# A change to a kernel

A Trainium2 kernel in raw Bass. Each change is traced through the code before it is run; then its result is given, and at the end why.

## The inputs

The reference program's inputs, by name, type and shape:

~~~text
L0_attn_Z_in: float32 [4, 256, 256]
L0_attn_A_l: float32 [32, 32]
L0_attn_r_l: float32 [1]
L0_attn_B_l: float32 [32, 32]
L0_attn_C_l: float32 [32, 32]
L0_ffn_rn_pre1: float32 [256]
L0_ffn_rn_pre2: float32 [256]
L0_ffn_rn_post1: float32 [256]
L0_ffn_rn_post2: float32 [256]
L0_ffn_rn_post: float32 [256]
L0_ffn_w_gate: float32 [256, 1024]
L0_ffn_w_up: float32 [256, 1024]
L0_ffn_w_down: float32 [1024, 256]
L0_ffn_router_w: float32 [256, 8]
L0_ffn_router_scale: float32 [256]
L0_ffn_per_expert_scale: float32 [8]
L0_ffn_we_gate: float32 [8, 256, 128]
L0_ffn_we_up: float32 [8, 256, 128]
L0_ffn_we_down: float32 [8, 128, 256]
L1_attn_w_dkv: float32 [128, 256]
L1_attn_w_q: float32 [256, 256]
L1_attn_w_uk: float32 [256, 128]
L1_attn_w_uv: float32 [256, 128]
L1_attn_w_o: float32 [256, 256]
L1_ffn_wg: float32 [256, 8]
L1_ffn_w1: float32 [8, 128, 256]
L1_ffn_w2: float32 [8, 256, 128]
~~~

## The kernel

This version passes the check below. Parts that the changes do not touch are left out, as marked.

~~~python
from collections import namedtuple
from contextlib import ExitStack
import concourse.bass as bass
from concourse import mybir
F32 = mybir.dt.float32
F32R = mybir.dt.float32r
U32 = mybir.dt.uint32
ALU = mybir.AluOpType
ACT = mybir.ActivationFunctionType
AX = mybir.AxisListType
P = 128
D = 256
TOKENS = 1024
TILES = TOKENS // P
BT = 4
BLK = BT * P
KC = D // P
E = 8
J0 = 8
U0 = J0 + E
U1 = E
LN_EPS = 1e-5
RMS_EPS = 1e-6
ROOT = float(D) ** -0.5
SA = 32
HEADS = 16
HD = D // HEADS
SLOT = 32
SEQ = 256
LAG = 2
STAGES = ["ffn0", "attn0", "ffn0", "ffn1", "attn1", "ffn1"]
WA = 2 * D + 2 * P + D + D + 2 * D
W_Q, W_C, W_K, W_V, W_O = 0, 2 * D, 3 * D, 4 * D, 5 * D
ROWS = 3 * HD
STEP = 64
Stage = namedtuple("Stage", "s kind p k before after d0 d1")
FAR = 3.0e38
NA = 3
N_SETUP = 6
def program(nc, x_in, w0, w1, wr, pre, posts, att0, r0, ident_in, cap_in, iota_in, wa, sel_in, bias_in, out,
            stages=STAGES):
    with ExitStack() as ctx:
        def sb(name, shape, dt=F32):
            return ctx.enter_context(nc.sbuf_tensor(name, shape, dt))
        def sem(name):
            return ctx.enter_context(nc.semaphore(name))
        ps = ctx.enter_context(nc.psum_tensor("ps", [P, 8, 512], F32))
# ... lines 48 to 53 left out
        NST = 2
# ... lines 55 to 69 left out
        comb = sb("comb", [P, BT, D])
        tmp = sb("tmp", [P, BT, D])
        sq = sb("sq", [P, BT, D], mybir.dt.bfloat16)
        bn = sb("bn", [P, BT, 6])
        mv = sb("mv", [P, BT, 2])
        zs = sb("zs", [P, BT])
        zs_e = sb("zs_e", [P, BT])
        half = sb("half", [P, BT])
        ssq = sb("ssq", [P, 3, BT])
        ssq_e = sb("ssq_e", [P, 3, BT])
        rinv = sb("rinv", [P, 3, BT])
        small = sb("small", [SA, BLK])
        lgt = small[0:E, :]
        pxs = small[:, :].rearrange("p (s d) -> p s d", s=2)
        lg = sb("lg", [P, BT, E])
        mx = sb("mx", [P, BT, 8])
        mi = sb("mi", [P, BT, 8], U32)
        mif = sb("mif", [P, BT, 8])
        lsh = sb("lsh", [P, BT, E])
        lex = sb("lex", [P, BT, E])
        eq = sb("eq", [P, BT, E, 4])
        selm = sb("selm", [P, BT, E])
        em = sb("em", [P, BT, E])
        esum = sb("esum", [P, BT])
        erec = sb("erec", [P, BT])
        gs = sb("gs", [P, BT, E])
        gs1 = sb("gs1", [P, BT, E])
        aff = sb("aff", [P, 2, BT, E])
        a0 = sb("a0", [SA, 3 * SA])
        r0c = sb("r0c", [P, 1])
        m0 = sb("m0", [P, 2, P])
        pt = sb("pt", [SA, SA])
        macc1 = gel[:, :, :].rearrange("p s (t d) -> p (s t) d", d=D)
        mt = gel[:, :, :].rearrange("p s (c d) -> p s c d", c=2)
        att = act32[:, :, :].rearrange("p s (c d) -> p s c d", c=2)
        with ExitStack() as first:
            def sb0(name, shape, dt=F32R):
                return first.enter_context(nc.sbuf_tensor(name, shape, dt))
            w0u_h = sb0("w0u_h", [P, U0, KC, 2, P])
            w0u_l = sb0("w0u_l", [P, U0, KC, 2, P])
            w0d_h = sb0("w0d_h", [P, U0, D])
            w0d_l = sb0("w0d_l", [P, U0, D])
        wa_h = sb("wa_h", [P, WA], F32R)
        wa_l = sb("wa_l", [P, WA], F32R)
        sel = sb("sel", [P, 4, 4, P], F32R)
        bias = sb("bias", [P, 3 * P])
        ch = sb("ch", [P, BLK], F32R)
        cl = sb("cl", [P, BLK], F32R)
        qh = sb("qh", [P, 2, BLK], F32R)
        ql = sb("ql", [P, 2, BLK], F32R)
        kh, kl = ah, al
        qs = sb("qs", [P, HEADS // 2, BLK], F32R)
        ks = sb("ks", [P, HEADS // 2, BLK], F32R)
        va = sb("va", [P, BT, HEADS, SLOT])
        pb = sb("pb", [P, 3, 3 * P])
        pbt = sb("pbt", [P, 2, 4, 3 * P])
        wa_raw = va[:, :, :, :].rearrange("p t h s -> p (t h s)")[:, 0:WA]
        sel_raw = pbt[:, :, :, :].rearrange("p g j q -> p (g j q)")[:, 0:16 * P]
        ot = [b[:, :, :].rearrange("p s (g q) -> p (s g) q", q=SEQ) for b in (gel, act32)]
        on = comb[:, 0:2, :]
        oth = sb("oth", [P, 2, KC, P], F32R)
        otl = sb("otl", [P, 2, KC, P], F32R)
        mark = sb("mark", [P, 1])
        nmin = sb("nmin", [P, 4, 2])
        rec = sb("rec", [P, 2, HEADS])
        x_in_s = [sem(f"x_loaded{b}") for b in range(2)]
        ident_s = sem("ident_loaded")
        pre_s = sem("pre_weights_loaded")
        const_s = sem("consts_loaded")
        stage_s = [sem(f"stage_loaded{i}") for i in range(NST)]
        out_s = sem("out_stored")
        setup_pool = sem("setup_pool")
        wr_split = sem("router_split")
        w_hi = sem("weights_hi")
        w_lo = sem("weights_lo")
        bn_s = sem("ln_stats")
        mv_s = sem("ln_mean_var")
        zse_s = sem("ln_var_eps")
        zs_s = sem("ln_scale")
        z_s = sem("z_ready")
        zt_s = sem("zt_ready")
        zh_s = sem("zh_ready")
        zl_s = sem("zl_ready")
        gu_s = sem("gate_up_ready")
        gelu_s = sem("gelu_ready")
        prod_s = sem("prod_ready")
        ah_s = sem("act_hi_ready")
        al_s = sem("act_lo_ready")
        down_s = sem("down_ready")
        acc_s = sem("moe_accumulated")
        h1_s = sem("hidden1_ready")
        ah1_s = sem("hidden1_hi_ready")
        al1_s = sem("hidden1_lo_ready")
        down1_s = sem("down1_ready")
        lgt_ps_s = sem("logits_t_in_psum")
        lgt_s = sem("logits_t_ready")
        lg_ps_s = sem("logits_in_psum")
        tk = sem("topk_steps")
        lsh_s = sem("logits_shifted")
        lex_s = sem("logits_exp")
        dsq_s = sem("dense_squares")
        msq_s = sem("moe_squares")
        csq_s = sem("sum_squares")
        rms_e_s = sem("rms_eps_added")
        rd_s = sem("dense_rms_ready")
        rm_s = sem("moe_rms_ready")
        rc_s = sem("sum_rms_ready")
        dn_s = sem("dense_normed")
        mn_s = sem("moe_normed")
# ... lines 179 to 198 left out
        qh_s = sem("q_hi")
        ql_s = sem("q_lo")
        c_ps = sem("ckv_in_psum")
        ch_s = sem("ckv_hi")
        cl_s = sem("ckv_lo")
        k_ps = sem("k_in_psum")
        kh_s = sem("k_hi")
        kl_s = sem("k_lo")
        v_ps = sem("v_in_psum")
        v_s = sem("v_ready")
        st_ps = sem("stack_in_psum")
        sta_s = sem("stack_by_act")
        std_s = sem("stack_by_dve")
        s_ps = sem("scores_in_psum")
        sm_s = sem("scores_biased")
        exp_s = sem("probs_ready")
        t_ps = sem("probs_t_in_psum")
        ptd_s = sem("probs_t_by_dve")
        pta_s = sem("probs_t_by_act")
        pv_ps = sem("pv_in_psum")
        ot_s = sem("out_t_ready")
        ob_ps = sem("out_back_in_psum")
        rec_s = sem("softmax_reciprocal")
        on_s = sem("out_normed")
        o2_ps = sem("out_normed_t_in_psum")
        oth_s = sem("out_hi")
        otl_s = sem("out_lo")
        y_ps = sem("attn1_out_in_psum")
        yt_s = sem("attn1_tile_added")
        block = ctx.enter_context(nc.Block())
        plan, blocks = [], {"ffn0": 0, "ffn1": 0, "attn0": 0, "attn1": 0}
        for s, kind in enumerate(stages):
            plan.append(Stage(s, kind, 2 * s, blocks[kind] * (2 if kind == "attn0" else 1),
                              stages[s - 1] if s else None, stages[s + 1] if s + 1 < len(stages) else None,
                              blocks["ffn0"], blocks["ffn1"]))
            blocks[kind] += 2
        f0, norms = blocks["ffn0"], 2 * len(stages)
        routed = {}
        for st in plan:
            if st.kind.startswith("ffn"):
                for b in range(2):
                    routed[st.kind, st.k + b] = len(routed)
        def zt_count(p):
            return sum(1 for st in plan if st.kind != "attn0" for b in range(2) if st.p + b <= p)
        def units(st, b, kind):
            return {"ffn0": U0, "ffn1": U1}[kind] * ({"ffn0": st.d0, "ffn1": st.d1}[kind] + b * (st.kind == kind))
        def before(st, b):
            return st.kind if b else st.before
        blocks_before_attn1 = [st.d1 for st in plan if st.kind == "attn1"][0] if "attn1" in stages else 0
        def prepare_at(st, b):
            return 5 if b == 0 else 4
        last_ffn0 = max(st.s for st in plan if st.kind == "ffn0")
        WL = 4
        TK = 11
        by_act = (1, 3)
        def copied(hd):
            mine = [j for j in range(4) if (j in by_act) == (hd % 4 in by_act)]
            return pta_s if hd % 4 in by_act else ptd_s, len(mine) * (hd // 4) + mine.index(hd % 4) + 1
        def turn_bank(hd):
            return (3, 4, 6)[hd % 3]
        def out_bank(n, t):
            return 5 if t and n % 2 else 7
        @block.sync
        def _(sp):
            def load_x(b):
                sp.dma_start(x[:, BT * b:BT * (b + 1), :],
                             x_in[BLK * b:BLK * (b + 1), :].rearrange("(t p) d -> p t d", p=P)).then_inc(x_in_s[b], 16)
            load_x(0)
            for u in range(U0 + U1):
                if u >= NST:
                    sp.wait_ge(w_lo, u - NST + 1)
                src, n = (w0[u], 3 * D) if u < U0 else (w1[u - U0], 2 * D)
                sp.dma_start(stage[:, u % NST, 0:n], src).then_inc(stage_s[u % NST], 16)
                if u == NST - 1:
                    load_x(1)
            if "attn1" in stages:
                for b in range(2):
                    sp.wait_ge(x_s[b], last_ffn0 + 1)
                sp.dma_start(wa_raw, wa).then_inc(wa_s, 16)
                sp.dma_start(sel_raw, sel_in.rearrange("p a b c -> p (a b c)")).then_inc(sel_in_s, 16)
                sp.dma_start(bias[:, :], bias_in).then_inc(sel_in_s, 16)
            for b in range(2):
                sp.wait_ge(x_s[b], len(stages))
                sp.dma_start(out[BLK * b:BLK * (b + 1), :].rearrange("(t p) d -> p t d", p=P),
                             x[:, BT * b:BT * (b + 1), :]).then_inc(out_s, 16)
            sp.wait_ge(out_s, 32)
        @block.gpsimd
        def _(pool):
            nc.gpsimd.memset(half[:, :], -0.5).then_inc(setup_pool, 1)
            nc.gpsimd.memset(wr_h[:, :, :, :].bitcast(F32), 0.0).then_inc(setup_pool, 1)
            nc.gpsimd.memset(wr_l[:, :, :, :].bitcast(F32), 0.0).then_inc(setup_pool, 1)
            pool.wait_ge(setup_pool, 1)
            state = {"rms": 0}
            def ln_scale(p):
                if p >= norms:
                    return
                kind = stages[p // 2]
                if kind == "ffn0":
                    mul, add = 1.0 + RMS_EPS, RMS_EPS * LN_EPS
                else:
                    mul, add = 1.0, LN_EPS
                pool.wait_ge(mv_s, p + 1)
                if p:
                    pool.wait_ge(zs_s, p)
                nc.gpsimd.tensor_scalar(zs_e[:, :], mv[:, :, 1], mul, add, ALU.mult, ALU.add).then_inc(zse_s, 1)
                pool.wait_ge(zse_s, p + 1)
                if p:
                    pool.wait_ge(z_s, p)
                nc.gpsimd.tensor_tensor(zs[:, :], zs_e[:, :], half[:, :], ALU.pow).then_inc(zs_s, 1)
            def rms(i, squares, ready, fb, mul, add):
                pool.wait_ge(squares, fb + 1)
                nc.gpsimd.tensor_scalar(ssq_e[:, i, :], ssq[:, i, :], mul, add, ALU.mult, ALU.add).then_inc(rms_e_s, 1)
                state["rms"] += 1
                pool.wait_ge(rms_e_s, state["rms"])
                nc.gpsimd.tensor_tensor(rinv[:, i, :], ssq_e[:, i, :], half[:, :], ALU.pow).then_inc(ready, 1)
            def moe_rms(fb):
                rms(1, msq_s, rm_s, fb, 1.0 / D, RMS_EPS)
            def sum_rms(fb):
                rms(2, csq_s, rc_s, fb, 4.0 / D, 4.0 * RMS_EPS)
# ... lines 318 to 340 left out
            for st in plan:
                for b in range(2):
# ... lines 343 to 346 left out
                    if st.kind == "ffn0":
                        rms(0, dsq_s, rd_s, st.k + b, 1.0 / D, RMS_EPS)
                    if st.kind == "ffn0" and not (b and st.after == "ffn1"):
                        moe_rms(st.k + b)
                        sum_rms(st.k + b)
# ... lines 352 to 357 left out
        def _(pe):
            def split3(o, lh, ll, rh, rl, start, stop, **kw):
                pe.matmul(o, lh, rh, start=start, stop=False, **kw)
                pe.matmul(o, ll, rh, start=False, stop=False, **kw)
                return pe.matmul(o, lh, rl, start=False, stop=stop, **kw)
            def transposes(p):
                pe.wait_ge(z_s, p + 1)
                if p == 0:
                    pe.wait_ge(ident_s, 16)
                for kc in range(KC):
                    for t in range(BT):
                        mm = pe.transpose(ps[:, kc, t * P:(t + 1) * P], z2[:, p % 2, t, kc * P:(kc + 1) * P],
                                          ident[:, :])
                mm.then_inc(zt_s, 1)
            def logits_t(which, bank, first):
                if first:
                    pe.wait_ge(wr_split, 1)
                for kc in range(KC):
                    mm = split3(ps[:, bank, :], wr_h[:, which, kc, :], wr_l[:, which, kc, :],
                                zh[:, kc, :], zl[:, kc, :], kc == 0, kc == KC - 1)
                mm.then_inc(lgt_ps_s, 1)
            def logits(bank, n):
                pe.wait_ge(lgt_s, n + 1)
                for t in range(BT):
                    mm = pe.transpose(ps[:, bank, t * E:(t + 1) * E], lgt[:, t * P:(t + 1) * P], ident[0:E, 0:E])
                mm.then_inc(lg_ps_s, 1)
            def left_downs(st, b):
                if before(st, b) == "ffn0":
                    for i in (LAG, 1):
                        down0(units(st, b, "ffn0") - i)
                if before(st, b) == "ffn1":
                    for i in (LAG, 1):
                        down1(units(st, b, "ffn1") - i)
            def block_start(st, b):
                if before(st, b) == "ffn0":
                    pe.wait_ge(prod_s, units(st, b, "ffn0") - 1)
                if before(st, b) == "ffn1":
                    pe.wait_ge(ah1_s, units(st, b, "ffn1"))
                if before(st, b) != "attn1":
                    transposes(st.p + b)
                left_downs(st, b)
            def split_ready(p):
                pe.wait_ge(zh_s, zt_count(p))
                pe.wait_ge(zl_s, zt_count(p))
# ... lines 402 to 452 left out
            def ffn1(st):
                k = st.k
                for b in range(2):
                    for c in range(U1):
                        n, fb = U1 * (k + b) + c, k + b
                        last_out = before(st, b) == "attn1"
                        if c == 0:
# ... lines 460 to 466 left out
                            if fb:
                                pe.wait_ge(tk, TK * routed["ffn1", fb - 1] + 1)
                            logits_t(1, 3, not f0)
                            if last_out:
                                out_turn(3, 0)
# ... lines 472 to 488 left out
            def down1(n):
                c, slot = n % U1, (U0 * f0 + n) % NA
                pe.wait_ge(al1_s, n + 1)
                if f0 or n >= 2:
                    pe.wait_ge(acc_s, E * f0 + n - 1)
                if "attn1" in stages and n == U1 * 2:
                    pe.wait_ge(yt_s, 8)
                for t in range(BT):
                    mm = split3(ps[:, 6 - 2 * (n % 2) + t // 2, (t % 2) * D:(t % 2 + 1) * D],
                                ah[:, slot, t * P:(t + 1) * P], al[:, slot, t * P:(t + 1) * P],
                                w1_h[:, c, D:], w1_l[:, c, D:], True, True)
                mm.then_inc(down1_s, 1)
            def attn1(st):
                p = st.p
                for b in range(2):
                    block_start(st, b)
                    if b:
                        out_back(1, 0)
                        out_back(1, 1)
                    pe.wait_ge(wal_s, WL)
                    pe.wait_ge(sel_s, 1)
                    split_ready(p + b)
                    for m in range(2):
                        for kc in range(KC):
                            w = W_Q + kc * D + m * P
                            mm = split3(ps[:, 2 + m, :], wa_h[:, w:w + P], wa_l[:, w:w + P], zh[:, kc, :], zl[:, kc, :],
                                        kc == 0, kc == KC - 1)
                        mm.then_inc(q_ps, 1)
                        if b:
                            for t in range(2):
                                (out_project if m else out_turn)(1, t)
                    for kc in range(KC):
                        w = W_C + kc * P
                        mm = split3(ps[:, 0, :], wa_h[:, w:w + P], wa_l[:, w:w + P], zh[:, kc, :], zl[:, kc, :],
                                    kc == 0, kc == KC - 1)
                    mm.then_inc(c_ps, 1)
                    for s in range(4):
                        stack(b, s)
                    pe.wait_ge(ch_s, b + 1)
                    pe.wait_ge(cl_s, b + 1)
                    if b:
                        pe.wait_ge(yt_s, 4)
                    for m in range(2):
                        w = W_K + m * P
                        split3(ps[:, 5 + m, :], wa_h[:, w:w + P], wa_l[:, w:w + P], ch[:, :], cl[:, :], True, True)\
                            .then_inc(k_ps, 1)
                    for t in range(BT):
                        mm = split3(ps[:, 7 * (1 - t // 2), (t % 2) * D:(t % 2 + 1) * D], ch[:, t * P:(t + 1) * P],
                                    cl[:, t * P:(t + 1) * P], wa_h[:, W_V:W_V + D], wa_l[:, W_V:W_V + D], True, True)
                    mm.then_inc(v_ps, 1)
                    for s in range(4, HEADS):
                        stack(b, s)
                    pe.wait_ge(sta_s, 8 * (b + 1))
                    pe.wait_ge(std_s, 8 * (b + 1))
                    pe.wait_ge(v_s, b + 1)
                    for hb in range(2 * HEADS):
                        hd = 2 * HEADS * b + hb
                        scores(hd)
                        if hb >= 2:
                            probs_turn(hd - 2)
                        if hb % 4 == 3 and hb >= 7:
                            pv(hd // 4 - 1)
                        for i, (at, step) in enumerate(zip((5, 7, 10, 12, 14), 2 * (out_back, out_turn, out_project))):
                            if hb == HEADS + at:
                                step(2 * b, i // 3)
                    probs_turn(2 * HEADS * (b + 1) - 2)
                    probs_turn(2 * HEADS * (b + 1) - 1)
                    out_project(2 * b, 1)
                    if b == 0 or st.after:
                        transposes(p + b + 1)
                    pv(8 * (b + 1) - 1)
                if st.after != "ffn1":
                    for step in (out_back, out_turn, out_project):
                        step(3, 0)
                        step(3, 1)
            def stack(b, s):
                half, i = divmod(s, HEADS // 2)
                m, pair = divmod(i, 4)
                if half == 0:
                    pe.wait_ge(qh_s, 2 * b + m + 1)
                    pe.wait_ge(ql_s, 2 * b + m + 1)
                else:
                    pe.wait_ge(kh_s, 2 * b + m + 1)
                    pe.wait_ge(kl_s, 2 * b + m + 1)
                if s == 2:
                    pe.wait_ge(ql_s, 2 * b + 2)
                if s == 3 and b == 0:
                    pe.wait_ge(acc_s, E * f0 + U1 * blocks_before_attn1)
                if s >= 4:
                    done = (HEADS * b + s - 4) // 2 + 1
                    pe.wait_ge(std_s if s % 2 else sta_s, done)
                hi, lo = (qh, ql) if half == 0 else (kh, kl)
                pe.matmul(ps[:, 1 + s % 4, :], sel[:, 2 * half, pair, :], hi[:, m, :], start=True, stop=False)
                pe.matmul(ps[:, 1 + s % 4, :], sel[:, 2 * half + 1, pair, :], lo[:, m, :], start=False, stop=True)\
                  .then_inc(st_ps, 1)
            def scores(hd):
                t0, h = (hd // HEADS % 2) * SEQ, hd % HEADS
                r0, r1 = STEP * (h % 2), STEP * (h % 2) + ROWS
                if hd >= 3:
                    pe.wait_ge(exp_s, hd - 2)
                pe.matmul(ps[:, hd % 3, 0:P], qs[r0:r1, h // 2, t0:t0 + P], ks[r0:r1, h // 2, t0:t0 + P],
                          start=True, stop=True)
                pe.matmul(ps[:, hd % 3, P:3 * P], qs[r0:r1, h // 2, t0 + P:t0 + 2 * P],
                          ks[r0:r1, h // 2, t0:t0 + 2 * P], start=True, stop=True).then_inc(s_ps, 1)
            def probs_turn(hd):
                pe.wait_ge(exp_s, hd + 1)
                if hd >= 3:
                    pe.wait_ge(*copied(hd - 3))
                for c in range(3):
                    mm = pe.transpose(ps[:, turn_bank(hd), c * P:(c + 1) * P], pb[:, hd % 3, c * P:(c + 1) * P],
                                      ident[:, :])
                mm.then_inc(t_ps, 1)
            def pv(g):
                n, gi = divmod(g, 4)
                for j in (2, 3):
                    pe.wait_ge(*copied(4 * g + j))
                if g >= 2:
                    pe.wait_ge(ot_s, g - 1)
                for c in range(2):
                    for j in range(4):
                        o = ps[SLOT * j:SLOT * (j + 1), 5, g % 2 * SEQ + c * P:(g % 2 + 1) * SEQ]
                        mm = pe.matmul(o, va[:, 2 * (n % 2) + c, 4 * gi + j, :],
                                       pbt[:, g % 2, j, c * SEQ:SEQ + c * P], start=c == 0, stop=c == 1,
                                       skip_group_check=True, tile_position=(0, SLOT * j))
                mm.then_inc(pv_ps, 1)
            def out_back(n, t):
                pe.wait_ge(ot_s, 4 * (n + 1))
                if n:
                    pe.wait_ge(yt_s, 2 * n + t * (1 - n % 2))
                elif t:
                    pe.wait_ge(yt_s, 1)
                else:
                    pe.wait_ge(v_s, 1)
                for g in range(4):
                    mm = pe.transpose(ps[:, out_bank(n, t), g * P:(g + 1) * P], ot[n % 2][:, g, t * P:(t + 1) * P],
                                      ident[:, :])
                mm.then_inc(ob_ps, 1)
            def out_turn(n, t):
                pe.wait_ge(on_s, 2 * n + t + 1)
                for kc in range(KC):
                    mm = pe.transpose(ps[:, out_bank(n, t), kc * P:(kc + 1) * P], on[:, t, kc * P:(kc + 1) * P],
                                      ident[:, :])
                mm.then_inc(o2_ps, 1)
            def out_project(n, t):
                pe.wait_ge(oth_s, 2 * n + t + 1)
                pe.wait_ge(otl_s, 2 * n + t + 1)
                for kc in range(KC):
                    w = W_O + kc * D
                    mm = split3(ps[:, out_bank(n, t), 0:D], oth[:, t, kc, :], otl[:, t, kc, :],
                                wa_h[:, w:w + D], wa_l[:, w:w + D], kc == 0, kc == KC - 1)
                mm.then_inc(y_ps, 1)
            def attn0(st):
                p, k = st.p, st.k
                left_downs(st, 0)
                pe.wait_ge(prod_s, U0 * st.d0)
                for b in range(2):
                    z = z2[:, (p + b) % 2, :, :]
                    pe.wait_ge(z_s, p + b + 1)
                    pe.wait_ge(a0_set, 3)
                    if b:
                        pe.wait_ge(mt_s, k + 2)
                        pe.wait_ge(px_s, k + 2)
                    for i in range(2):
                        for c in range(2):
                            for t in range(2):
                                pe.matmul(ps[:, i, c * D + t * P:c * D + (t + 1) * P],
                                          z[:, 2 * i + t, c * P:(c + 1) * P], m0[:, t, :], start=True, stop=True)
                        pe.matmul(ps[0:SA, 2 + i, 0:D], pt[:, :], z[0:SA, 2 * i, :], start=True, stop=True)\
                          .then_inc(mt_ps_s, 1)
                    if b:
                        pe.wait_ge(att_s, k + 2)
                    else:
# ... lines 661 to 689 left out
        def _(act):
            def weights_hi(u):
                act.wait_ge(stage_s[u % NST], 16 * (u // NST + 1))
                raw = stage[:, u % NST, :]
                if u < U0:
                    if u == 0:
                        act.wait_ge(pre_s, 16)
                    for kc in range(KC):
                        nc.scalar.activation(w0u_h[:, u, kc, :, :], raw[:, kc * D:(kc + 1) * D], ACT.Copy,
                                             scale=pre_c[:, int(u >= J0), kc:kc + 1])
                    nc.scalar.activation(w0d_h[:, u, :], raw[:, 2 * D:3 * D], ACT.Copy).then_inc(w_hi, 1)
                else:
                    nc.scalar.activation(w1_h[:, u - U0, :], raw[:, 0:2 * D], ACT.Copy).then_inc(w_hi, 1)
            def z_hi(p):
                act.wait_ge(zt_s, zt_count(p))
                for kc in range(KC):
                    a = nc.scalar.activation(zh[:, kc, :], ps[:, kc, :], ACT.Copy)
                a.then_inc(zh_s, 1)
            def squares(i, src, wait, before, done, fb):
                act.wait_ge(*wait)
                if before[1]:
                    act.wait_ge(*before)
                for t in range(BT):
                    a = nc.scalar.activation(sq[:, t, :], src(t), ACT.Square, accum_out=ssq[:, i, t:t + 1])
                a.then_inc(done, 1)
            def logits_t_out(n, bank):
                act.wait_ge(lgt_ps_s, n + 1)
                nc.scalar.activation(lgt, ps[0:E, bank, :], ACT.Copy).then_inc(lgt_s, 1)
            def exps(n):
                act.wait_ge(lsh_s, n + 1)
                nc.scalar.activation(lex[:, :, :], lsh[:, :, :], ACT.Exp).then_inc(lex_s, 1)
            def gelu(n):
                act.wait_ge(gu_s, n + 1)
                if n >= 2:
                    act.wait_ge(prod_s, n - 1)
                nc.scalar.activation(gel[:, n % 2, :], ps[:, 2 * (n % 2), :], ACT.Gelu_apprx_tanh).then_inc(gelu_s, 1)
            def act_hi(n):
                act.wait_ge(prod_s, n + 1)
                if n >= NA:
                    act.wait_ge(down_s, n - NA + 1)
                nc.scalar.activation(ah[:, n % NA, :], act32[:, n % 2, :], ACT.Copy).then_inc(ah_s, 1)
            def moe_squares(fb):
                squares(1, lambda t: macc[:, t, :], (acc_s, E * (fb + 1)), (dsq_s, fb + 1), msq_s, fb)
            def sum_squares(fb):
                squares(2, lambda t: comb[:, t, :], (comb_s, fb + 1), (msq_s, fb + 1), csq_s, fb)
            def left_hi(st, b):
                if before(st, b) == "ffn0":
                    act_hi(units(st, b, "ffn0") - 1)
# ... lines 738 to 775 left out
                            left_hi(st, b)
                            if before(st, b) != "attn1":
                                z_hi(p + b)
                            if before(st, b) == "attn1":
                                out_hi(3, 0)
                                out_hi(3, 1)
                            logits_t_out(routed["ffn1", fb], 3)
                        act.wait_ge(h1_s, n + 1)
                        if n >= NA:
                            act.wait_ge(down1_s, n - NA + 1)
                        if n >= 2:
                            act.wait_ge(al1_s, n - 1)
                        elif n == 0 and f0:
                            act.wait_ge(al_s, U0 * f0)
                        if c == 0 and before(st, b) == "attn1":
                            act.wait_ge(ob_ps, 8)
                        nc.scalar.activation(act32[:, n % 2, :], ps[:, n % 3, :], ACT.Relu)
                        nc.scalar.activation(ah[:, (U0 * f0 + n) % NA, :], ps[:, n % 3, :], ACT.Relu).then_inc(ah1_s, 1)
                        if c == 2:
                            exps(routed["ffn1", fb])
                        if before(st, b) == "ffn0" and c == 1:
                            moe_squares(f0 - 1)
                        if before(st, b) == "ffn0" and c == 4:
                            sum_squares(f0 - 1)
                        if fb == 1 and c == 2 and "attn1" in stages:
                            act.wait_ge(wa_s, 16)
                            nc.scalar.activation(wa_h[:, :], wa_raw, ACT.Copy).then_inc(wah_s, 1)
                        if fb == 1 and c == 4 and "attn1" in stages:
                            act.wait_ge(sel_in_s, 32)
                            nc.scalar.activation(sel[:, :, :, :].rearrange("p a b c -> p (a b c)"), sel_raw,
                                                 ACT.Copy).then_inc(sel_s, 1)
            def attn1(st):
                p = st.p
                for b in range(2):
                    if b == 0:
                        z_hi(p)
                    for m in range(2):
                        act.wait_ge(q_ps, 2 * b + m + 1)
                        nc.scalar.activation(qh[:, m, :], ps[:, 2 + m, :], ACT.Copy, scale=-(HD ** -0.5))\
                          .then_inc(qh_s, 1)
                        if b and m == 0:
                            out_hi(1, 0)
                            out_hi(1, 1)
                    act.wait_ge(c_ps, b + 1)
                    nc.scalar.activation(ch[:, :], ps[:, 0, :], ACT.Copy).then_inc(ch_s, 1)
                    for m in range(2):
                        act.wait_ge(k_ps, 2 * b + m + 1)
                        nc.scalar.activation(kh[:, m, :], ps[:, 5 + m, :], ACT.Copy).then_inc(kh_s, 1)
                    for s in range(0, HEADS, 2):
                        act.wait_ge(st_ps, HEADS * b + s + 1)
                        dst = (qs if s < HEADS // 2 else ks)[:, s % (HEADS // 2), :]
                        nc.scalar.activation(dst, ps[:, 1 + s % 4, :], ACT.Copy).then_inc(sta_s, 1)
                    for hb in range(2 * HEADS):
                        hd = 2 * HEADS * b + hb
                        if hb == HEADS + 8:
                            out_hi(2 * b, 0)
                        if hb == HEADS + 15:
                            out_hi(2 * b, 1)
                        act.wait_ge(sm_s, hd + 1)
                        if hd >= 3:
                            act.wait_ge(t_ps, hd - 2)
                        nc.scalar.activation(pb[:, hd % 3, 0:P], ps[:, hd % 3, 0:P], ACT.Exp,
                                             bias=nmin[:, hd % 4, 0:1], scale=-1.0)
                        nc.scalar.activation(pb[:, hd % 3, P:3 * P], ps[:, hd % 3, P:3 * P], ACT.Exp,
                                             bias=nmin[:, hd % 4, 1:2], scale=-1.0).then_inc(exp_s, 1)
                        if hb >= 3 and (hd - 3) % 4 in by_act:
                            probs_t(hd - 3)
                        if hb % 4 == 0 and hb >= 8:
                            out_t(hd // 4 - 2)
                    out_t(8 * (b + 1) - 2)
                    for i in (3, 2, 1):
                        if (4 - i) in by_act:
                            probs_t(2 * HEADS * (b + 1) - i)
                    if b == 0 or st.after:
                        z_hi(p + b + 1)
                    out_t(8 * (b + 1) - 1)
                if st.after != "ffn1":
                    out_hi(3, 0)
                    out_hi(3, 1)
            def probs_t(hd):
                act.wait_ge(t_ps, hd + 1)
                if hd >= 8:
                    act.wait_ge(pv_ps, hd // 4 - 1)
                nc.scalar.activation(pbt[:, hd // 4 % 2, hd % 4, :], ps[:, turn_bank(hd), 0:3 * P], ACT.Copy)\
                  .then_inc(pta_s, 1)
            def out_t(g):
                act.wait_ge(pv_ps, g + 1)
                if g >= 8:
                    act.wait_ge(ob_ps, 2 * (g // 4 - 1))
                nc.scalar.activation(ot[g // 4 % 2][:, g % 4, :], ps[:, 5, g % 2 * SEQ:(g % 2 + 1) * SEQ], ACT.Copy).then_inc(ot_s, 1)
            def out_hi(n, t):
                act.wait_ge(o2_ps, 2 * n + t + 1)
                nc.scalar.activation(oth[:, t, :, :].rearrange("p c q -> p (c q)"), ps[:, out_bank(n, t), 0:D], ACT.Copy)\
                  .then_inc(oth_s, 1)
            def attn0(st):
                k = st.k
                left_hi(st, 0)
                moe_squares(st.d0 - 1)
                for b in range(2):
                    for i in range(2):
                        n = k + 2 * b + i
                        act.wait_ge(mt_ps_s, n + 1)
                        if b:
                            act.wait_ge(o0_s, n - 1)
                        elif i == 0:
                            act.wait_ge(prod_s, U0 * st.d0)
                        nc.scalar.activation(mt[:, i, :, :], ps[:, i, :], ACT.Copy).then_inc(mt_s, 1)
                    for i in range(2):
                        n = k + 2 * b + i
                        act.wait_ge(sc_ps_s, n + 1)
                        if n == k:
                            act.wait_ge(al_s, U0 * st.d0)
                        nc.scalar.activation(att[:, i, :, :], ps[:, 4 + i, :], ACT.Relu).then_inc(att_s, 1)
                    if b == 0:
                        sum_squares(st.d0 - 1)
                if st.after:
                    z_hi(st.p + 2)
            act.dma_start(pre_c[:, :, :], pre).then_inc(pre_s, 16)
            act.dma_start(ident[:, :], ident_in).then_inc(ident_s, 16)
            act.dma_start(wr_raw[:, :, :, :], wr).then_inc(const_s, 16)
            act.dma_start(a0[:, :], att0).then_inc(const_s, 16)
            act.dma_start(r0c[:, :], r0.partition_broadcast(P)).then_inc(const_s, 16)
            act.dma_start(cap_c[:, :], cap_in).then_inc(const_s, 16)
            act.dma_start(iota_b[:, :], iota_in.partition_broadcast(P)).then_inc(const_s, 16)
            act.dma_start(post_b[:, :], posts.partition_broadcast(P)).then_inc(const_s, 16)
            if "ffn0" in stages:
                weights_hi(0)
            for st in plan:
                {"ffn0": ffn0, "ffn1": ffn1, "attn0": attn0, "attn1": attn1}[st.kind](st)
        @block.vector
        def _(dve):
            steps = {"tk": 0}
            step = sem("setup_dve")
            V = nc.vector
# ... lines 910 to 923 left out
            def router_weights():
                dve.wait_ge(const_s, 16 * N_SETUP)
                dve.wait_ge(pre_s, 16)
                dve.wait_ge(setup_pool, 3)
                for kc in range(KC):
                    V.tensor_scalar(wr_raw[:, 0, kc, :], wr_raw[:, 0, kc, :], pre_c[:, 2, kc:kc + 1], ROOT,
                                    ALU.mult, ALU.mult).then_inc(step, 1)
                dve.wait_ge(step, KC)
                V.tensor_copy(wr_h[:, :, :, 0:E], wr_raw[:, :, :, :]).then_inc(step, 1)
                dve.wait_ge(step, 1 + KC)
                V.tensor_tensor(wr_l[:, :, :, 0:E], wr_raw[:, :, :, :], wr_h[:, :, :, 0:E].bitcast(F32),
                                ALU.subtract).then_inc(wr_split, 1)
# ... lines 936 to 964 left out
            def z_lo(p):
                dve.wait_ge(zh_s, zt_count(p))
                for kc in range(KC):
                    i = V.tensor_tensor(zl[:, kc, :], ps[:, kc, :], zh[:, kc, :].bitcast(F32), ALU.subtract)
                i.then_inc(zl_s, 1)
            def tstep(i):
                i.then_inc(tk, 1)
                steps["tk"] += 1
            def tdone():
                dve.wait_ge(tk, steps["tk"])
# ... lines 975 to 1033 left out
            def acc0(n):
                fb, c = divmod(n, U0)
                if c < J0:
                    return
                e = c - J0
                if e == 0 and fb:
                    dve.wait_ge(mn_s, fb)
                accumulate(macc, down_s, n + 1, E * fb + e, e, 6 if e % 2 == 0 else 4, fb % 2,
                           TK * (routed["ffn0", fb] + 1))
            def product(n):
                dve.wait_ge(gelu_s, n + 1)
                if n >= 2:
                    dve.wait_ge(ah_s, n - 1)
                    dve.wait_ge(al_s, n - 1)
                V.tensor_tensor(act32[:, n % 2, :], gel[:, n % 2, :], ps[:, 2 * (n % 2) + 1, :], ALU.mult)\
                 .then_inc(prod_s, 1)
            def act_lo(n):
                dve.wait_ge(ah_s, n + 1)
                if n >= NA:
                    dve.wait_ge(down_s, n - NA + 1)
                V.tensor_tensor(al[:, n % NA, :], act32[:, n % 2, :], ah[:, n % NA, :].bitcast(F32), ALU.subtract)\
                 .then_inc(al_s, 1)
            def dense_norm(fb):
                dve.wait_ge(rd_s, fb + 1)
                if fb:
                    dve.wait_ge(fin_s, fb)
                for t in range(BT):
                    i = V.scalar_tensor_tensor(comb[:, t, :], ps[:, 4 + t // 2, (t % 2) * D:(t % 2 + 1) * D],
                                               rinv[:, 0, t:t + 1], post_b[:, 0:D], ALU.mult, ALU.mult)
                i.then_inc(dn_s, 1)
            def moe_norm(fb):
                dve.wait_ge(rm_s, fb + 1)
                dve.wait_ge(dn_s, fb + 1)
                if fb:
                    dve.wait_ge(x_s[(fb - 1) % 2], x_count(fb - 1))
                for t in range(BT):
                    i = V.scalar_tensor_tensor(tmp[:, t, :], macc[:, t, :], rinv[:, 1, t:t + 1],
                                               post_b[:, D:2 * D], ALU.mult, ALU.mult)
                i.then_inc(mn_s, 1)
                dve.wait_ge(mn_s, fb + 1)
                V.tensor_tensor(comb[:, :, :], comb[:, :, :], tmp[:, :, :], ALU.add).then_inc(comb_s, 1)
            def finish0(fb, b):
                dve.wait_ge(rc_s, fb + 1)
                dve.wait_ge(comb_s, fb + 1)
                for t in range(BT):
                    i = V.scalar_tensor_tensor(tmp[:, t, :], comb[:, t, :], rinv[:, 2, t:t + 1],
                                               post_b[:, 2 * D:3 * D], ALU.mult, ALU.mult)
                i.then_inc(fin_s, 1)
                dve.wait_ge(fin_s, fb + 1)
                xb = x[:, BT * b:BT * (b + 1), :]
                V.tensor_tensor(xb, xb, tmp[:, :, :], ALU.add).then_inc(x_s[b], 1)
            def x_count(fb):
                return [st.s for st in plan if st.kind == "ffn0" and st.k == fb // 2 * 2][0] + 1
            def left_lo(st, b):
                left_acc(st, b, 3)
                if before(st, b) == "ffn0":
                    act_lo(units(st, b, "ffn0") - 1)
            def left_acc(st, b, i):
                if before(st, b) == "ffn0":
                    acc0(units(st, b, "ffn0") - i)
                if before(st, b) == "ffn1":
                    acc1(units(st, b, "ffn1") - i)
            def prepare(p, part):
                if p < norms:
                    (normalise if part else ln_stats)(p)
# ... lines 1099 to 1178 left out
            def stage_of(fb):
                return [st.s for st in plan if st.kind == "ffn1" and st.k == fb // 2 * 2][0]
# ... lines 1181 to 1185 left out
                elif e == 0 and f0:
                    dve.wait_ge(prod_s, U0 * f0)
                if e == 0 and fb == 2 and "attn1" in stages:
                    dve.wait_ge(ob_ps, 6)
                accumulate(macc1, down1_s, n + 1, E * f0 + n, e, 6 - 2 * (n % 2), b, TK * (routed["ffn1", fb] + 1))
                if e == E - 1:
                    dve.wait_ge(acc_s, E * f0 + n + 1)
                    xb = x[:, BT * b:BT * (b + 1), :]
                    V.scalar_tensor_tensor(xb, macc1[:, :, :], 0.5, xb, ALU.mult, ALU.add).then_inc(x_s[b], 1)
            def attn1(st):
                p = st.p
                for b in range(2):
                    left_acc(st, b, 3)
                    z_lo(p + b)
                    if b:
                        out_norm(1, 0)
                        out_norm(1, 1)
                    for m in range(2):
                        dve.wait_ge(qh_s, 2 * b + m + 1)
                        V.scalar_tensor_tensor(ql[:, m, :], ps[:, 2 + m, :], -(HD ** -0.5), qh[:, m, :].bitcast(F32),
                                               ALU.mult, ALU.subtract).then_inc(ql_s, 1)
                        if b:
                            for t in range(2):
                                if m:
                                    out_add(p, 1, t)
                                else:
                                    out_lo(1, t)
                        else:
                            left_acc(st, b, 2 - m)
                    dve.wait_ge(ch_s, b + 1)
                    V.tensor_tensor(cl[:, :], ps[:, 0, :], ch[:, :].bitcast(F32), ALU.subtract).then_inc(cl_s, 1)
                    for s in (1, 3):
                        stack_out(b, s)
                    for m in range(2):
                        dve.wait_ge(kh_s, 2 * b + m + 1)
                        V.tensor_tensor(kl[:, m, :], ps[:, 5 + m, :], kh[:, m, :].bitcast(F32), ALU.subtract)\
                         .then_inc(kl_s, 1)
                    dve.wait_ge(v_ps, b + 1)
                    dve.wait_ge(wal_s, WL + 2)
                    for t in range(BT):
                        v = ps[:, 7 * (1 - t // 2), (t % 2) * D:(t % 2 + 1) * D].rearrange("p (h d) -> p h d", d=HD)
                        i = V.tensor_copy(va[:, t, :, 0:HD], v)
                    i.then_inc(v_s, 1)
                    for s in range(5, HEADS, 2):
                        stack_out(b, s)
                    for hb in range(2 * HEADS):
                        hd = 2 * HEADS * b + hb
                        if hb in (HEADS + 6, HEADS + 13):
                            out_norm(2 * b, hb // (HEADS + 13))
                        if hb == HEADS + 9:
                            out_lo(2 * b, 0)
                        if hb == HEADS + 11:
                            out_add(p, 2 * b, 0)
                        bias_min(hd)
                        if hb >= 3 and (hd - 3) % 4 not in by_act:
                            probs_t(hd - 3)
                        if hb == 6 or hb == 10:
                            prepare(p + b + 1, hb // 8)
                    for i in (3, 2, 1):
                        if (4 - i) not in by_act:
                            probs_t(2 * HEADS * (b + 1) - i)
                    out_lo(2 * b, 1)
                    out_add(p, 2 * b, 1)
                if st.after != "ffn1":
                    for t in range(2):
                        out_norm(3, t)
                    for t in range(2):
                        out_lo(3, t)
                    for t in range(2):
                        out_add(p, 3, t)
            def stack_out(b, s):
                dve.wait_ge(st_ps, HEADS * b + s + 1)
                V.tensor_copy((qs if s < HEADS // 2 else ks)[:, s % (HEADS // 2), :], ps[:, 1 + s % 4, :])\
                 .then_inc(std_s, 1)
            def bias_min(hd):
                dve.wait_ge(s_ps, hd + 1)
                if hd >= 4:
                    dve.wait_ge(exp_s, hd - 3)
                if hd == 0:
                    dve.wait_ge(sel_in_s, 32)
                for c, (lo, hi) in enumerate(((0, P), (P, 3 * P))):
                    s = ps[:, hd % 3, lo:hi]
                    i = V.tensor_tensor_reduce(s, s, bias[:, lo:hi], 1.0, FAR, ALU.add, ALU.min,
                                               nmin[:, hd % 4, c:c + 1])
                i.then_inc(sm_s, 1)
            def probs_t(hd):
                dve.wait_ge(t_ps, hd + 1)
                if hd >= 8:
                    dve.wait_ge(pv_ps, hd // 4 - 1)
                V.tensor_copy(pbt[:, hd // 4 % 2, hd % 4, :], ps[:, turn_bank(hd), 0:3 * P]).then_inc(ptd_s, 1)
            def out_norm(n, t):
                c = 2 * n + t + 1
                dve.wait_ge(ob_ps, c)
                if c > 2:
                    dve.wait_ge(o2_ps, c - 2)
                o = ps[:, out_bank(n, t), :].rearrange("p (h s) -> p h s", s=SLOT)
                V.reciprocal(rec[:, t, :], o[:, :, HD]).then_inc(rec_s, 1)
                dve.wait_ge(rec_s, c)
                V.tensor_tensor(on[:, t, :].rearrange("p (h d) -> p h d", d=HD), o[:, :, 0:HD],
                                rec[:, t, :].rearrange("p (h o) -> p h o", o=1).broadcast_to([P, HEADS, HD]),
                                ALU.mult).then_inc(on_s, 1)
            def out_lo(n, t):
                dve.wait_ge(oth_s, 2 * n + t + 1)
                V.tensor_tensor(otl[:, t, :, :].rearrange("p c q -> p (c q)"), ps[:, out_bank(n, t), 0:D],
                                oth[:, t, :, :].rearrange("p c q -> p (c q)").bitcast(F32), ALU.subtract)\
                 .then_inc(otl_s, 1)
            def out_add(p, n, t):
                c = 2 * n + t + 1
                dve.wait_ge(y_ps, c)
                xt = x[:, 2 * n + t, :]
                V.tensor_tensor(xt, xt, ps[:, out_bank(n, t), 0:D], ALU.add).then_inc(yt_s, 1)
                if t == 1 and n % 2:
                    dve.wait_ge(yt_s, c)
                    V.memset(mark[:, :], 0.0).then_inc(x_s[n // 2], 1)
            def attn0_setup():
                dve.wait_ge(const_s, 16 * N_SETUP)
                for t in range(2):
                    i = V.tensor_scalar(m0[:, t, :], ident[:, :], r0c[:, 0:1], None, ALU.mult)
                i.then_inc(a0_set, 1)
                dve.wait_ge(a0_set, 1)
                V.tensor_copy(m0[0:SA, 0, 0:SA], a0[:, 0:SA]).then_inc(a0_set, 1)
                dve.wait_ge(pt_ps_s, 1)
                V.tensor_copy(pt[:, :], ps[0:SA, 7, 0:SA]).then_inc(a0_set, 1)
            def attn0(st):
# ... lines 1310 to 1313 left out
                for b in range(2):
# ... lines 1315 to 1343 left out
                    if b == 0:
                        prepare(p + 2, 0)
                        prepare(p + 2, 1)
            if "ffn0" not in stages:
                router_weights()
            prepare(0, 0)
# ... lines 1350 to 1354 left out
def kernel(**inputs):
# ... lines 1356 to 1387 left out
    arrays = {
        "x": a["L0_attn_Z_in"].reshape(TOKENS, D), "w0": w0, "w1": w1, "wr": wr, "pre": pre, "posts": posts,
        "att0": att0, "r0": a["L0_attn_r_l"], "ident": np.eye(P, dtype=np.float32), "cap": cap,
        "iota": np.tile(np.arange(E, dtype=np.float32), BT), "wa": wa, "sel": sel, "bias": bias,
# ... lines 1392 to 1394 left out
    args = [nc.dram_tensor(f"in_{k}_dram", v.shape, mybir.dt.from_np(v.dtype), kind="ExternalInput").ap()
            for k, v in arrays.items()]
    out = nc.dram_tensor("out_dram", (TOKENS, D), F32, kind="ExternalOutput").ap()
# ... lines 1398 to 1401 left out
~~~

## The check

Each version is built for the chip and then run in the instruction-level simulator with its race detector on. The run must end, and the outputs must be finite and agree with the reference within bounds. A version can fail by a data race, a semaphore race, a deadlock, NaN or inf, wrong values, a read of memory that it has not written, or a refusal by the build. The simulator fills memory that was never written with NaN and refuses most reads of bytes that still belong to an earlier tile. The race detector takes semaphore waits and drains, with what follows from them, as order. Queue order serves between TensorE's matmuls and transposes, except in the row-tile case below; on another engine it does not order a compute instruction's write after an earlier compute instruction's read, whatever the distance. It also counts as data races, when nothing orders them, two engines on one PSUM bank and 32-partition quadrant, reads included; two matmuls from different row tiles of one tiling mode into one bank and quadrant; and two Pool instructions in which different Q7 cores both read or both write the same 16 partitions, the cores being counted from each operand's start partition. A wait on an engine's compute instruction covers its earlier compute instructions. Most reads of SBUF or PSUM bytes last written under another tensor's name are refused, padding included.

## Change 1, to the kernel above

~~~diff
--- before.py
+++ after.py
@@ -121,7 +121,7 @@
         qs = sb("qs", [P, HEADS // 2, BLK], F32R)
         ks = sb("ks", [P, HEADS // 2, BLK], F32R)
         va = sb("va", [P, BT, HEADS, SLOT])
-        pb = sb("pb", [P, 3, 3 * P])
+        pb = sb("pb", [P, 4, 3 * P])
         pbt = sb("pbt", [P, 2, 4, 3 * P])
         wa_raw = va[:, :, :, :].rearrange("p t h s -> p (t h s)")[:, 0:WA]
         sel_raw = pbt[:, :, :, :].rearrange("p g j q -> p (g j q)")[:, 0:16 * P]
@@ -544,18 +544,19 @@
                     for hb in range(2 * HEADS):
                         hd = 2 * HEADS * b + hb
                         scores(hd)
-                        if hb >= 2:
-                            probs_turn(hd - 2)
-                        if hb % 4 == 3 and hb >= 7:
-                            pv(hd // 4 - 1)
+                        if hb >= 3:
+                            probs_turn(hd - 3)
+                        if hb % 4 == 0 and hb >= 8:
+                            pv(hd // 4 - 2)
                         for i, (at, step) in enumerate(zip((5, 7, 10, 12, 14), 2 * (out_back, out_turn, out_project))):
                             if hb == HEADS + at:
                                 step(2 * b, i // 3)
-                    probs_turn(2 * HEADS * (b + 1) - 2)
-                    probs_turn(2 * HEADS * (b + 1) - 1)
+                    for i in (3, 2, 1):
+                        probs_turn(2 * HEADS * (b + 1) - i)
                     out_project(2 * b, 1)
                     if b == 0 or st.after:
                         transposes(p + b + 1)
+                    pv(8 * (b + 1) - 2)
                     pv(8 * (b + 1) - 1)
                 if st.after != "ffn1":
                     for step in (out_back, out_turn, out_project):
@@ -595,15 +596,15 @@
                 if hd >= 3:
                     pe.wait_ge(*copied(hd - 3))
                 for c in range(3):
-                    mm = pe.transpose(ps[:, turn_bank(hd), c * P:(c + 1) * P], pb[:, hd % 3, c * P:(c + 1) * P],
+                    mm = pe.transpose(ps[:, turn_bank(hd), c * P:(c + 1) * P], pb[:, hd % 4, c * P:(c + 1) * P],
                                       ident[:, :])
                 mm.then_inc(t_ps, 1)
             def pv(g):
                 n, gi = divmod(g, 4)
                 for j in (2, 3):
                     pe.wait_ge(*copied(4 * g + j))
-                if g >= 2:
-                    pe.wait_ge(ot_s, g - 1)
+                if g:
+                    pe.wait_ge(ot_s, g)
                 for c in range(2):
                     for j in range(4):
                         o = ps[SLOT * j:SLOT * (j + 1), 5, g % 2 * SEQ + c * P:(g % 2 + 1) * SEQ]
@@ -827,27 +828,27 @@
                         nc.scalar.activation(dst, ps[:, 1 + s % 4, :], ACT.Copy).then_inc(sta_s, 1)
                     for hb in range(2 * HEADS):
                         hd = 2 * HEADS * b + hb
+                        if hb >= 4 and hd % 4 in by_act:
+                            probs_t(hd - 4)
                         if hb == HEADS + 8:
                             out_hi(2 * b, 0)
                         if hb == HEADS + 15:
                             out_hi(2 * b, 1)
                         act.wait_ge(sm_s, hd + 1)
-                        if hd >= 3:
-                            act.wait_ge(t_ps, hd - 2)
-                        nc.scalar.activation(pb[:, hd % 3, 0:P], ps[:, hd % 3, 0:P], ACT.Exp,
+                        if hd >= 4:
+                            act.wait_ge(t_ps, hd - 3)
+                        nc.scalar.activation(pb[:, hd % 4, 0:P], ps[:, hd % 3, 0:P], ACT.Exp,
                                              bias=nmin[:, hd % 4, 0:1], scale=-1.0)
-                        nc.scalar.activation(pb[:, hd % 3, P:3 * P], ps[:, hd % 3, P:3 * P], ACT.Exp,
+                        nc.scalar.activation(pb[:, hd % 4, P:3 * P], ps[:, hd % 3, P:3 * P], ACT.Exp,
                                              bias=nmin[:, hd % 4, 1:2], scale=-1.0).then_inc(exp_s, 1)
-                        if hb >= 3 and (hd - 3) % 4 in by_act:
-                            probs_t(hd - 3)
                         if hb % 4 == 0 and hb >= 8:
                             out_t(hd // 4 - 2)
-                    out_t(8 * (b + 1) - 2)
-                    for i in (3, 2, 1):
+                    for i in (4, 3, 2, 1):
                         if (4 - i) in by_act:
                             probs_t(2 * HEADS * (b + 1) - i)
                     if b == 0 or st.after:
                         z_hi(p + b + 1)
+                    out_t(8 * (b + 1) - 2)
                     out_t(8 * (b + 1) - 1)
                 if st.after != "ffn1":
                     out_hi(3, 0)
@@ -1237,11 +1238,11 @@
                         if hb == HEADS + 11:
                             out_add(p, 2 * b, 0)
                         bias_min(hd)
-                        if hb >= 3 and (hd - 3) % 4 not in by_act:
-                            probs_t(hd - 3)
+                        if hb >= 4 and hd % 4 not in by_act:
+                            probs_t(hd - 4)
                         if hb == 6 or hb == 10:
                             prepare(p + b + 1, hb // 8)
-                    for i in (3, 2, 1):
+                    for i in (4, 3, 2, 1):
                         if (4 - i) not in by_act:
                             probs_t(2 * HEADS * (b + 1) - i)
                     out_lo(2 * b, 1)
~~~

### Trace

1. Diff in order, no judgement.
 - `pb` goes from 3 to 4 slots of 384 fp32, +1536 bytes per partition.
 - PE loop: `probs_turn` lags `scores` by 3 instead of 2; `pv(hd//4 - 2)` runs at `hb % 4 == 0`, `hb >= 8`; the tail has three turns, then `out_project`, `transposes`, two `pv`.
 - `probs_turn` reads `pb[hd % 4]`; `pv` waits `ot_s >= g` for `g >= 1`.
 - ACT: `probs_t(hd - 4)` opens the trip; exp writes `pb[hd % 4]` after `t_ps >= hd - 3`; the tail copies from i = 4, and `out_t(8(b+1)-2)` moves below `z_hi`.
 - DVE: `probs_t(hd - 4)` after `bias_min`; tail from i = 4.

2. Space. After `first` closes, its region (65536 + 32768 = 98304 bytes) is reused. Second set: `wa_h/l` 14336, `sel` 8192, `bias` 1536, `ch/cl` 4096, `qh/ql` 8192, `qs/ks` 32768, `va` 8192, `pb` 6144, `pbt` 12288, `oth/otl` 4096, small 164: 100004, against 98468 before. The high water therefore rises 1536 bytes. The printed tensors from `comb` to `pt` add 16228. Others are declared in left-out lines; sizes guessed from uses (`x`, `z2`, `zh/zl`, `stage`, `w1`, `ah/al`, `gel`, `act32`, `macc`, constants) come to about 93000, so roughly 209000 bytes of the about 208 KiB that the Trainium skill's SBUF page leaves usable. The exact total cannot be formed; a small risk stays.

3. Are `pb` slots reused safely? The exp of head 4 writes slot 0 and waits `t_ps >= 1`, so turn 0, the only reader of that slot, is done. Middle: head 20 waits 17, turn 16 done. Block 1: head 32 waits 29, turn 28 done. Heads 0 to 3 use fresh slots. Reads: `probs_turn(hd)` waits `exp_s >= hd + 1`, and that increment is on the second activation, which covers the first. Writer and reader both use `% 4`; PSUM score banks stay `% 3`, where `scores(hd)` waits `exp_s >= hd - 2`, head hd-3 read out.

4. Does exp's `t_ps` wait starve? ACT trip 4 needs turn 0; PE issues that at hb 3, after `scores(3)`, which waits `exp_s >= 1`. Exp 0 needs only `sm_s`. At trip 20, turn 16 is at PE hb 19, and it waits `exp_s >= 17` and `copied(13)`, ACT trip 17. All point to earlier trips.

5. Turn banks 3, 4, 6. Turn hd waits `copied(hd - 3)`. For PE hb = 12: turn 9 waits `copied(6)`; head 6 is on DVE, trip 10, and needs turn 6 from PE hb 9. For hb = 13: turn 10 waits `copied(7)`, ACT trip 11. Counts: ACT's list (1, 3), so `copied(7)` = `pta_s` 2·1 + 1 + 1 = 4, its fourth copy (1, 3, 5, 7). DVE's `copied(6)` is 4 (0, 2, 4, 6). Order per engine is unchanged.

6. Is every head copied exactly once? In-loop copies reach 31 - 4 = 27; the filter `hd % 4` equals `(hd - 4) % 4`. The tail covers 28 to 31: ACT takes i = 3 and 1 (29, 31), DVE i = 4 and 2 (28, 30). In block 1 the `hb >= 4` guard keeps head 32 from copying head 28 again. PE turns: in-loop 0 to 28, tail 29, 30, 31.

7. `pv` placement and `pbt`. hb 8 gives pv(0), hb 28 pv(5), tail pv(6), pv(7); block 1 hb 8 is hd 40, pv(8). Inputs: pv(0) waits `copied(2)` and `copied(3)`, which cover heads 0 and 1 as earlier work on the same engines. Reuse: `probs_t(8)` at DVE trip 12 waits `pv_ps >= 1`, pv(0) at PE hb 8. The tail's `probs_t(28..31)` wait `pv_ps >= 6`, pv(5) at hb 28, before PE's tail. In block 1, head 60 waits 14, pv(13), at hb 28 there.

8. Bank 5. Could pv(g) write while ACT reads the other half for g-1? The bank rule makes that a conflict whatever the half. Now `ot_s >= g` means `out_t(g-1)` has finished. That copy is at ACT trip 4g + 4, while pv(g) is at PE hb 4g + 8, so the stronger wait is met. For g = 8, `ot_s >= 8` needs out_t(7), from the previous block's tail. In the other direction, `out_t(g)` waits `pv_ps >= g + 1`, and pv(g+1) waits for it. No overlap.

9. Tail for a cycle: PE turns 29 to 31, `out_project(2b,1)`, `transposes`, pv(6), pv(7); ACT copies 29 and 31, `z_hi`, out_t(6), out_t(7). Turn 31 needs `copied(28)`, DVE's first tail copy, which needs turn 28, PE hb 31. `out_project` needs `out_hi(2b,1)` at ACT trip 31 and `out_lo(2b,1)` after DVE's tail copies; those need turn 30, already issued. `transposes` needs `z_s`, prepared at DVE trips 6 and 10. `z_hi` then runs. pv(6) needs `ot_s >= 6`, out_t(5) at trip 28; pv(7) needs out_t(6), which needs only pv(6) and stands after `z_hi`, already released. Had `z_hi` followed pv(7) there would be a knot, but PE issues `transposes` first. No cycle.

10. `transposes` write banks 0 and 1, last used by heads 30 and 31; turn 31 waited `exp_s >= 32`, so ACT is done, and DVE through `sm_s`.

11. Woven-in output steps. PE hb 21 `out_back(2b,0)` waits `ot_s >= 4`: out_t(3) at ACT trip 20 needs pv(3), PE hb 20. Trip 20 itself needs turn 16, PE hb 19. DVE trip 22 `out_norm` needs that step; PE hb 23 needs trip 22; ACT trip 24 `out_hi` needs hb 23; DVE trip 25 `out_lo`, PE hb 26, DVE trip 27, PE hb 28, DVE trip 29, PE hb 30, ACT trip 31. At DVE trip 24 `probs_t(20)` needs turn 20, PE hb 23. At PE hb 28, pv(5) before the step needs `copied(23)`, ACT trip 27, and out_t(4), trip 24. ACT trip 31 opens with head 27, turned at PE hb 30. All closed.

12. After the block: out_back(1,1) in bank 5 waits `ot_s >= 8`, so the later out_t(6) and out_t(7) are included. out_t(14) waits `ob_ps >= 4`, met early in block 1. The next stage's bank 3 logits follow pv(15), which waited `copied(62)` and `copied(63)`. `ffn1`'s first lines are partly left out, but its `out_hi(3, ...)` stands after out_t(15) on ACT.

13. Weighing. Slots, counts, banks and waits agree through first, middle and last trips. The riskiest new access is pv(g) writing bank 5 near `out_t(g-1)`, closed by `pe.wait_ge(ot_s, g)`; the moved `out_t` is freed because `transposes` precede both tail `pv`. Remaining doubt is SBUF room. Forecast: it should pass.

Verdict before the run: it passes the check (chance of passing: 91 in 100).

### Result

The version passed the check.

## Why change 1 passed

A near version failed with a data race:

~~~text
PsumBankConflict: PSUM bank conflict (core 0): Activation READ(ps) and the earlier PE WRITE(ps) both use PSUM bank 5, partitions 0-31, and nothing orders them: the earlier instruction is PE instruction #2306 and engine Activation is only synchronized with PE instructions through #2301.
Prior Instruction I-3202 :  PE Matmult out=[dt.float32@ps_set+2944:[[4096, 32], [1, 128]]] in=[dt.float32@pbt_set+1792:[[3072, 128], [1, 128]], dt.float32@va_set+1920:[[2048, 128], [1, 32]]] start_tensor_calc=False stop_tensor_calc=True tile_size=(128, 32) tile_position=(0, 0) 
[cut]
~~~

From that version to this one:

~~~diff
--- before.py
+++ after.py
@@ -251,5 +251,5 @@
         WL = 4
         TK = 11
-        by_act = (3,)
+        by_act = (1, 3)
         def copied(hd):
             mine = [j for j in range(4) if (j in by_act) == (hd % 4 in by_act)]
@@ -604,6 +604,6 @@
                 for j in (2, 3):
                     pe.wait_ge(*copied(4 * g + j))
-                if g >= 2:
-                    pe.wait_ge(ot_s, g - 1)
+                if g:
+                    pe.wait_ge(ot_s, g)
                 for c in range(2):
                     for j in range(4):
~~~

The weak spot is bank 5 in the tail. PE issues `pv(8 * (b + 1) - 2)` and `pv(8 * (b + 1) - 1)` back to back, while ACT now runs `out_t(8 * (b + 1) - 2)` below `z_hi`, after its last copies. In the loop, `copied(4 * g + 3)` already orders `pv(g)` behind `out_t(g-1)`: ACT makes that copy at the top of trip 4g+7, and `out_t(g-1)` stands in trip 4g+4, or for g = 8 in the tail of block 0. In the tail the copy of head 31 precedes `out_t(6)`, so that cover ends. What remains is `pe.wait_ge(ot_s, g)`: `pv(7)` waits for 7, which is `out_t(6)` done.

The near version waited only for `g - 1`. Its message shows this. Offset 2944 is bank 5, second half, c = 1; `va_set+1920` is token tile 3, head 12. So the writer is j = 0 of `pv(7)` or `pv(15)`, its fifth matmul, #2306. ACT was synchronized through #2301, the last matmul of the `pv` before, which is what `out_t` had waited for. The reader is likely `out_t(6)` or `out_t(14)`; the message does not name it.

The halves differ, but the check, the message and the Trainium skill's PSUM page all count bank and quadrant, not address. In the passing kernel above, ACT issued `out_t(6)` before the copy of head 31 that `pv(7)` awaits.

On a chip. No chip run of this version is shown, and a pass in the simulator leaves that open.

The trace in hindsight. The forecast was right. Steps 8 and 9 decided it: the bank rule with `ot_s >= g`, then the tail without a cycle.

Step 8 is false in "That copy is at ACT trip 4g + 4" for g = 7 and g = 15: the loop of the block ends before that trip, and `out_t(6)` and `out_t(14)` are in the tails, as step 9 lists for block 0. Those are the places where the wait is indispensable. Its "pv(g) is at PE hb 4g + 8" fails likewise for the tail's `pv(6)` and `pv(7)`.

Step 9 is false in "Had `z_hi` followed pv(7) there would be a knot": the knot needs `transposes` behind `pv(7)` on PE, since `pv(7)` awaits `out_t(6)`, which follows `z_hi`, which awaits `transposes`.

Step 2 guessed about 93000 bytes for left-out tensors; the build settles the room. Step 12 rested on partly left-out `ffn1`.

To carry over. When a PSUM reader is moved below copies whose completion its next writer awaited, check in the epilogue that a wait, or what follows from one, still orders that writer behind the reader, even if they use different halves of the bank.
